# A change to a kernel

A Trainium2 kernel in raw Bass. Each change is traced through the code before it is run; then its result is given, and at the end why.

## The inputs

The reference program's inputs, by name, type and shape:

~~~text
x: float32 [2, 1024, 256]
ctx_1024: float32 [2, 77, 256]
L0_attn_g1: float32 [256]
L0_attn_Wq: float32 [1024, 256]
L0_attn_Wkv: float32 [128, 256]
L0_attn_Wout: float32 [256, 1024]
L0_attn_g2: float32 [256]
L0_xattn_W_q: float32 [256, 256]
L0_xattn_b_q: float32 [256]
L0_xattn_W_k: float32 [256, 256]
L0_xattn_b_k: float32 [256]
L0_xattn_W_v: float32 [256, 256]
L0_xattn_b_v: float32 [256]
L0_xattn_W_out: float32 [256, 256]
L0_xattn_b_out: float32 [256]
L0_ffn_w_router: float32 [256, 4]
L0_ffn_w_v: float32 [4, 256, 2048]
L0_ffn_w_proj: float32 [4, 1024, 256]
~~~

## The kernel

This version passes the check below. Parts that the changes do not touch are left out, as marked.

~~~python
import itertools
from contextlib import ExitStack
import concourse.bass as bass
from concourse import mybir
F32 = mybir.dt.float32
F32R = mybir.dt.float32r
I32 = mybir.dt.int32
ACT = mybir.ActivationFunctionType
ALU = mybir.AluOpType
AX = mybir.AxisListType
P = 128
BATCH, SEQ, DIM = 2, 1024, 256
TOKENS = BATCH * SEQ
TILES = TOKENS // P
TPB = SEQ // P
CH = DIM // P
HEADS, DH = 16, 64
GROUPS = 4
HPG = HEADS // GROUPS
QKV = HEADS * DH + 2 * DH
NQ = 3
QB = QKV // NQ
CTX, CPAD = 77, 80
XH, XD = 16, 16
HK = XH * CPAD
HKC = HK // P
HALF = HKC // CH
SB = 4 * CTX
EXP, HID = 4, 1024
SORTED = TOKENS // P + EXP - 1
ROW = DIM + 1
EPS = 1e-5
SIM_SCALE = 16.0
RING = 4
KV = TPB + 2
XS = 4
WB = 3
STAGES = [
    ("heads_out", 3, -1, 0.00), ("probs_turn", 0, -3, 0.02), ("probs_turn", 1, -3, 0.04),
    ("q_norm", 0, 1, 0.05), ("probs_turn", 2, -3, 0.07), ("z2_turn", 0, -2, 0.08),
    ("out_turn", 0, -1, 0.10), ("q_high", 0, 1, 0.11), ("out_turn", 1, -1, 0.12), ("q_low", 0, 1, 0.16),
    ("probs_v", 0, -3, 0.22), ("xq", 0, -2, 0.23), ("norm_x", 0, 2, 0.24), ("heads_out", 0, 0, 0.26),
    ("out_proj", 0, -1, 0.28), ("z_turn", 0, 2, 0.34),
    ("xo_turn", 0, -3, 0.41), ("q_turn", 0, 1, 0.38),
    ("scores", 0, -2, 0.42), ("q_turn", 1, 1, 0.43), ("scores", 1, -2, 0.46), ("xa_norm", 0, -1, 0.45),
    ("q_turn", 2, 1, 0.47), ("scores", 2, -2, 0.50), ("q_turn", 3, 1, 0.51), ("heads_out", 1, 0, 0.51),
    ("scores", 3, -2, 0.54), ("q_turn", 4, 1, 0.55), ("x1_stats", 0, -1, 0.56), ("qkv", 0, 2, 0.58),
    ("xattn_out", 0, -3, 0.61), ("qkv", 1, 2, 0.62), ("probs_exp", 0, -2, 0.64), ("qkv", 2, 2, 0.66),
    ("z2_norm", 0, -1, 0.68), ("probs_sum", 0, -2, 0.69), ("qkv_squares", 0, 2, 0.72),
    ("x2_logits", 0, -3, 0.74), ("heads_out", 2, 0, 0.76), ("qkv_sums", 0, 2, 0.78),
]
X_PARTS = [(0, 2), (2, TPB), (TPB, TILES)]
ONCE = [("kv", 0, -2, 6, 0), ("kv", 1, -2, 6, 0), ("kv", 2, -2, 7, 0), ("kv", 3, -2, 7, 0),
        ("stats", 1, -2, 7, 0), ("blocks", 0, -1, 7, 0), ("stats", 2, 3, 3, 0), ("blocks", 0, 4, 3, 1)]
ONCE += [("v_turn", n, slot, 5 + n, b) for b, slot in ((0, 0), (1, 5)) for n in range(3)]
READER = {
    "kv": ["dve"] * 4, "z_turn": ["act"], "qkv": ["act"] * 3, "q_turn": ["act"] * 5,
    "heads_out": ["dve"] * 4, "out_turn": ["act"] * 2, "out_proj": ["dve"], "z2_turn": ["act"],
    "xq": ["act"], "scores": ["dve"] * 4, "probs_turn": ["act"] * 3, "probs_v": ["dve"], "xo_turn": ["act"],
    "xattn_out": ["dve"], "v_turn": ["act"] * 3,
}
LN = 4
AHEAD = 3
LATER = {"pe": 0, "dve": 2, "act": 3, "pool": 3}
AT_THE_END = {"xattn_out": 0.61, "x2_logits": 0.74}
UNITS = 2 * EXP * CH
EARLY = [("weights_high", 0, TILES, 6), ("weights_high", 1, TILES, 6), ("weights_low", 0, TILES, 7),
# ... lines 68 to 71 left out
EARLY_UNITS = 8
RAW = 4
IDLE_POSITIONS = 8
MIN_POSITIONS = 8
FIRST_SLOT, LAST_SLOT = -2, TILES - 1 + 3
def plan_steps():
    steps, start = [], []
    for t in range(TILES):
        for g in range(GROUPS):
            start.append(len(steps))
            steps += [(t, g, j) for j in range(t % TPB + 1)]
    start.append(len(steps))
    return steps, start
def plan_side(start, freed):
    positions, side = [], []
    counts = {e: sum(1 for q, _ in freed if q == e) for e in ("act", "dve")}
    def fill(name, part):
        if name not in READER:
            return None
        e = READER[name][part]
        counts[e] += 1
        freed.append((e, counts[e]))
        return len(freed) - 1
    for slot in range(FIRST_SLOT, LAST_SLOT + 1):
        if 0 <= slot < TILES:
            own = range(start[GROUPS * slot], start[GROUPS * (slot + 1)])
            ks = []
            most = len(own) - AHEAD
            for n, k in enumerate(own[:most]):
                ks += [k] + [None] * (max(most, MIN_POSITIONS - AHEAD) * (n + 1) // most - len(ks) - 1)
            ks += own[most:]
        else:
            ks = [None] * IDLE_POSITIONS
        here = [[] for _ in ks]
        placed = []
        for name, part, shift, at in STAGES:
            n = int(at * len(ks))
            if name == "heads_out" and shift == 0 and 0 <= slot < TILES:
                n = max(n, ks.index(start[GROUPS * slot + part + 1] - 1) + 1)
            if slot > TILES and name in AT_THE_END:
                at = AT_THE_END[name]
                n = int(at * len(ks))
            placed.append((n, at, name, part, slot + shift))
        for n, at, name, part, t in sorted(placed):
            if not 0 <= t < TILES:
                continue
            here[n].append((name, part, t))
        for name, n, its_slot, at in EARLY:
            if slot == its_slot:
                here[at].append((name, n, TILES))
        for name, n, its_slot, at, b in ONCE:
            if slot == its_slot:
                here[at].append((name, n, b))
        if slot == -1:
            ks += [None] * max(LATER.values())
            here += [[] for _ in range(max(LATER.values()))]
        positions += ks
        side += [[(name, part, t, fill(name, part)) for name, part, t in stages] for stages in here]
    return positions, side
def build(nc, x, wqkv_t, wout_t, g1, g2, ctx_t, xwq_t, xwk_t, xwv_t, xwout_t, biases, xbout,
          wr_t, w_v, w_proj, out):
    steps, group_start = plan_steps()
    N_STEPS = len(steps)
    freed = []
    positions, side = plan_side(group_start, freed)
    group_end = {group_start[n + 1] - 1: n for n in range(len(group_start) - 1)}
    job_of = {(name, part, t): job for here in side for name, part, t, job in here}
    N_SIDE = len(freed)
    x_rows = x.rearrange("(t p) d -> p t d", p=P)
    with ExitStack() as keep:
        def sem(name):
            return keep.enter_context(nc.semaphore(name))
        def sb(ctx, name, shape, dt=F32):
            return ctx.enter_context(nc.sbuf_tensor(name, shape, dt))
# ... lines 146 to 153 left out
        ident = sb(keep, "ident", [P, P])
# ... lines 155 to 161 left out
        early = ExitStack()
# ... lines 163 to 166 left out
        ss = sb(early, "ss", [P, HEADS + 2])
        ssc = sb(early, "ssc", [P, HEADS + 2])
        qn = sb(early, "qn", [P, HEADS + 2, DH])
        qhl = sb(early, "qhl", [P, HEADS + 2, 2, DH], F32R)
        kdup = sb(early, "kdup", [P, 2, 2, DH])
        qT = [sb(early, f"qT{n}", [P, HEADS, P], F32R) for n in range(2)]
        kT = sb(early, "kT", [P, KV, 2, P], F32R)
        vhi = sb(early, "vhi", [P, KV, DH + 2], F32R)
        vlo = sb(early, "vlo", [P, KV, DH + 2], F32R)
# ... lines 176 to 180 left out
        own = sb(early, "own", [P, 8, CPAD])
# ... lines 182 to 187 left out
        on = [sb(early, f"on{n}", [P, HEADS * DH]) for n in range(2)]
# ... lines 189 to 253 left out
        S = [keep.enter_context(nc.psum_tensor(f"S{n}", [P, 512], F32)) for n in range(AHEAD)]
        O = [keep.enter_context(nc.psum_tensor(f"O{n}", [P, 512], F32)) for n in range(2)]
        W = [keep.enter_context(nc.psum_tensor(f"W{n}", [P, 512], F32)) for n in range(WB)]
        HT = [W[2], S[2]]
        sorted_rows = nc.dram_tensor("sorted_rows", [SORTED * P, ROW], F32, kind="Internal").ap()
        x_in = [sem(f"x_in{n}") for n in range(len(X_PARTS))]
        w_in = sem("w_in")
# ... lines 261 to 266 left out
        side_ready = sem("side_ready")
        act_freed = sem("act_freed")
        dve_freed = sem("dve_freed")
# ... lines 270 to 279 left out
        ss_ready = sem("ss_ready")
        ssc_ready = sem("ssc_ready")
        rn_ready = sem("rn_ready")
        qhi_ready = sem("qhi_ready")
        qlo_ready = sem("qlo_ready")
        kdup_ready = sem("kdup_ready")
        v_ready = sem("v_ready")
        s_ready = sem("s_ready")
        p_ready = sem("p_ready")
# ... lines 289 to 292 left out
        pv_done = sem("pv_done")
# ... lines 294 to 297 left out
        qn_ready = sem("qn_ready")
# ... lines 299 to 341 left out
        def freed_wait(eng, job):
            if job >= WB:
                who, n = freed[job - WB]
                eng.wait_ge(act_freed if who == "act" else dve_freed, n)
        def store(pool, n):
            pool.wait_ge(res_ready, n + 1)
            pool.indirect_dma_start(out=out, out_offset=bass.IndirectOffsetOnAxis(
                ap=xs[:, n % XS, DIM:ROW].bitcast(I32), axis=0), in_=res[:, n % 2, :], in_offset=None,
                bounds_check=TOKENS - 1, oob_is_err=False).then_inc(stored[n % 2], 16)
        def program(engine):
            for n in range(len(positions) + LATER[engine]):
                k = positions[n] if n < len(positions) else None
                m = n - LATER[engine]
                yield k, side[m] if m >= 0 else []
        def on_diagonal(k):
            return steps[k][2] == steps[k][0] % TPB
        diagonals = list(itertools.accumulate(int(on_diagonal(k)) for k in range(N_STEPS)))
        def ph_wait(eng, k):
            if on_diagonal(k):
                eng.wait_ge(ph_by_dve, diagonals[k])
            else:
                eng.wait_ge(ph_by_act, k + 1 - diagonals[k])
        def freed_count(name, part, t):
            return freed[job_of[name, part, t]][1]
        def job_count(name, part, t):
            return job_of[name, part, t] + 1
        @block.sync
        def _(sp):
            def load_x(n):
                lo, hi = X_PARTS[n]
                sp.dma_start(xall[:, lo:hi, 0:DIM], x_rows[:, lo:hi, :]).then_inc(x_in[n], 16)
            load_x(0)
            sp.dma_start(wk[:], xwk_t.rearrange("(c p) n -> p c n", p=P)).then_inc(kv_in, 16)
            sp.dma_start(wv[:], xwv_t.rearrange("(c p) n -> p c n", p=P)).then_inc(kv_in, 16)
            sp.dma_start(ctxs[:], ctx_t.rearrange("(c p) n -> p c n", p=P)).then_inc(kv_in, 16)
            sp.dma_start(bcol[:], biases).then_inc(kv_in, 16)
            load_x(1)
            sp.dma_start(wq2[:], xwq_t.rearrange("(c p) n -> p c n", p=P)).then_inc(wk_in, 16)
            sp.dma_start(wo2[:], xwout_t.rearrange("(c p) n -> p c n", p=P)).then_inc(wk_in, 16)
            sp.dma_start(wout[:], wout_t.rearrange("(c p) n -> p c n", p=P)).then_inc(wo_in, 16)
            sp.dma_start(g2b[:], g2.rearrange("(a n) -> a n", a=1).broadcast_to([P, DIM])).then_inc(rows_in, 16)
            sp.dma_start(boutb[:], xbout.rearrange("(a n) -> a n", a=1).broadcast_to([P, DIM])).then_inc(rows_in, 16)
            sp.dma_start(wrb[:], wr_t.rearrange("(a e) n -> a e n", a=1).broadcast_to([P, EXP, DIM])).then_inc(rows_in, 16)
            load_x(2)
            sp.wait_ge(x_in[2], 16)
            sp.wait_ge(consts, 10)
            for n in range(SORTED):
                sp.dma_start(sorted_rows[n * P:(n + 1) * P, :], pad_row[:]).then_inc(pad_out, 16)
            sp.wait_ge(pv_done, N_STEPS)
            sp.wait_ge(v_ready, 2 * TILES)
            for n in range(UNITS):
                e, c, a = n // (2 * CH), n // 2 % CH, n % 2
                if n >= RAW:
                    sp.wait_ge(wlo_ready, n - RAW + 1)
                sp.dma_start(raw[:, n % RAW, :], w_v[e, c * P:(c + 1) * P, a * HID:(a + 1) * HID])\
                    .then_inc(raw_in[n % RAW], 16)
                if RAW <= n + 1 < RAW + EXP:
                    e = n + 1 - RAW
                    sp.dma_start(wps[:, e], w_proj[e].rearrange("(c p) n -> p c n", p=P)).then_inc(ffn_w, 16)
            sp.wait_ge(scattered, 16 * TILES)
            for n in range(SORTED):
                if n >= XS:
                    sp.wait_ge(stored[(n - XS) % 2], 16 * ((n - XS) // 2 + 1))
                sp.dma_start(xs[:, n % XS, :], sorted_rows[n * P:(n + 1) * P, :]).then_inc(xs_in[n % XS], 16)
        @block.gpsimd
        def _(pool):
# ... lines 408 to 428 left out
            def roots_of_x(n):
                lo, hi = X_PARTS[n]
                pool.wait_ge(stats_in, n + 1)
                nc.gpsimd.tensor_tensor(rstd[:, lo:hi], rin[:, lo:hi], half[:, 0:hi - lo], ALU.pow).then_inc(rstd_ok, 1)
            roots_of_x(0)
            n_root = 0
            def root():
                nonlocal n_root
                n_root += 1
                pool.wait_ge(ln_step, n_root)
                nc.gpsimd.tensor_tensor(rs2[:, n_root % LN, :], ri2[:, n_root % LN, :], half[:, 0:1], ALU.pow).then_inc(ln_root, 1)
            for k, stages in program("pool"):
# ... lines 441 to 445 left out
                for name, part, t, job in stages:
                    if name == "stats":
                        roots_of_x(part)
                    elif name == "qkv_sums":
                        pool.wait_ge(ssc_ready, t + 1)
                        if t >= 1:
                            pool.wait_ge(qn_ready, t)
                        nc.gpsimd.tensor_tensor(rn[:, 0:HEADS + 1], ssc[:, 0:HEADS + 1], half[:, 0:HEADS + 1],
                                                ALU.pow).then_inc(rn_ready, 1)
                    elif name == "q_low":
                        pool.wait_ge(qhi_ready, t + 1)
                        pool.wait_ge(qlo_ready, t + 1)
                        if t >= KV:
                            pool.wait_ge(pv_done, group_start[GROUPS * TPB * ((t - KV) // TPB + 1)])
                        vs = t % KV
                        nc.gpsimd.tensor_copy(vhi[:, vs, 0:DH], qhl[:, HEADS + 1, 0, :].bitcast(F32)).then_inc(v_ready, 1)
                        nc.gpsimd.tensor_copy(vlo[:, vs, 0:DH], qhl[:, HEADS + 1, 1, :].bitcast(F32)).then_inc(v_ready, 1)
                    elif name == "out_proj":
                        root()
                    elif name == "xa_norm":
                        pool.wait_ge(rows_in, 48)
                        pool.wait_ge(xa_ready, t + 1)
                        nc.gpsimd.tensor_tensor(xa[:], xa[:], g2b[:], ALU.mult).then_inc(xa_step, 1)
                        pool.wait_ge(xa_step, t + 1)
                        nc.gpsimd.tensor_tensor(xall[:, t, 0:DIM], xall[:, t, 0:DIM], xa[:], ALU.add)\
# ... lines 471 to 496 left out
        @block.scalar
        def _(act):
            def carry_off(G_):
                act.wait_ge(pv_done, group_start[G_ + 1])
                if G_ >= 2:
                    act.wait_ge(rl_ready, G_ - 1)
                nc.scalar.copy(oT[0:DH + 1, G_ % 2, :], O[G_ % 2][0:DH + 1, :]).then_inc(ot_ready, 1)
            def weights_high(n):
                act.wait_ge(raw_in[n % RAW], 16 * (n // RAW + 1))
                nc.scalar.copy(whl[:, n, 0, :], raw[:, n % RAW, :]).then_inc(whi_ready, 1)
            act.dma_start(g1c[:], g1).then_inc(w_in, 16)
            act.dma_start(wqkv[:], wqkv_t.rearrange("(c p) n -> p c n", p=P)).then_inc(w_in, 16)
            for n, (k, stages) in enumerate(program("act")):
# ... lines 510 to 522 left out
                for name, part, t, job in stages:
# ... lines 524 to 528 left out
                    elif name == "qkv":
                        act.wait_ge(side_ready, job + 1)
                        if t >= 1 and part == 0:
                            act.wait_ge(qn_ready, t)
                            act.wait_ge(sq_ready, t)
                        nc.scalar.copy(qraw[:, part * QB:(part + 1) * QB], W[job % WB][:, 0:QB]).then_inc(act_freed, 1)
                    elif name == "qkv_squares":
                        act.wait_ge(act_freed, freed_count("qkv", 2, t))
                        if t >= 1:
                            act.wait_ge(ss_ready, t)
                        nc.scalar.activation(sq[:], qraw[:], ACT.Square).then_inc(sq_ready, 1)
                    elif name == "q_high":
                        act.wait_ge(qn_ready, t + 1)
                        if t >= 1:
                            act.wait_ge(side_ready, job_count("q_turn", 4, t - 1))
                            act.wait_ge(v_ready, 2 * t)
                            act.wait_ge(kdup_ready, 2 * t)
                        nc.scalar.copy(qhl[:, :, 0, :], qn[:]).then_inc(qhi_ready, 1)
                    elif name == "q_turn" and part < 4:
                        act.wait_ge(side_ready, job + 1)
                        if t >= 2:
                            act.wait_ge(s_ready, group_start[GROUPS * (t - 1)])
                        nc.scalar.copy(qT[t % 2][:, 4 * part:4 * part + 4, :].rearrange("p h q -> p (h q)"),
                                       W[job % WB][:]).then_inc(act_freed, 1)
                    elif name == "q_turn" and part == 4:
                        act.wait_ge(side_ready, job + 1)
                        if t >= KV:
                            act.wait_ge(s_ready, group_start[GROUPS * TPB * ((t - KV) // TPB + 1)])
                        nc.scalar.copy(kT[:, t % KV].rearrange("p a k -> p (a k)"), W[job % WB][:, 0:2 * P])\
                            .then_inc(act_freed, 1)
                    elif name == "out_turn":
                        act.wait_ge(side_ready, job + 1)
                        if t >= 1 and part == 0:
                            act.wait_ge(side_ready, job_count("out_proj", 0, t - 1))
                        nc.scalar.copy(onT[:, 4 * part:4 * part + 4, :].rearrange("p c q -> p (c q)"), W[job % WB][:])\
                            .then_inc(act_freed, 1)
                    elif name == "z2_turn":
                        act.wait_ge(side_ready, job + 1)
# ... lines 567 to 592 left out
                    elif name == "probs_turn":
                        act.wait_ge(side_ready, job + 1)
                        if t >= 1 and part == 0:
                            act.wait_ge(side_ready, job_count("probs_v", 0, t - 1))
                        c = min(4, HKC - 4 * part)
                        nc.scalar.copy(pT[:, 4 * part:4 * part + c, :].rearrange("p c q -> p (c q)"),
                                       W[job % WB][:, 0:c * P]).then_inc(act_freed, 1)
            act.wait_ge(act_freed, max(n for e, n in freed if e == "act"))
            act.wait_ge(pe_ready, TILES)
            act.wait_ge(qhi_ready, TILES)
            act.sem_inc(act_done, 1)
            act.wait_ge(logit_ready, TILES)
            act.wait_ge(pe_done, 1)
# ... lines 606 to 608 left out
            def rows_high(n):
                act.wait_ge(f_turn, n + 1)
                if n >= 1:
                    act.wait_ge(up_ready, 2 * n)
                nc.scalar.copy(fzh[:].rearrange("p c n -> p (c n)"), W[0][:, 0:DIM]).then_inc(fzh_ready, 1)
            def hidden_out(n):
                for c in range(2):
                    act.wait_ge(h_turned, 2 * n + c + 1)
                    if n >= 1 and c == 0:
                        act.wait_ge(down_ready, n)
                    nc.scalar.copy(hT[:, 4 * c:4 * c + 4, :].rearrange("p c q -> p (c q)"), HT[c][:]).then_inc(hT_ready, 1)
# ... lines 620 to 632 left out
        def _(dve):
# ... lines 634 to 636 left out
            def own_step(ins):
                nonlocal n_self
                n_self += 1
                ins.then_inc(ln_self, 1)
                dve.wait_ge(ln_self, n_self)
            def root_of(src):
                nonlocal n_ln
                n_ln += 1
                n = n_ln % LN
                own_step(nc.vector.bn_stats(st2[:], src))
                own_step(nc.vector.bn_aggr(mv2[:, n, :], st2[:]))
                if n_ln > LN:
                    dve.wait_ge(ln_root, n_ln - LN)
                nc.vector.tensor_scalar(ri2[:, n, :], mv2[:, n, 1:2], EPS, None, ALU.add).then_inc(ln_step, 1)
            def normed(out_, src):
                nonlocal n_used
                n_used += 1
                dve.wait_ge(ln_root, n_used)
                return nc.vector.tensor_scalar(out_, src, mv2[:, n_used % LN, 0:1], rs2[:, n_used % LN, :],
                                               ALU.subtract, ALU.mult)
            def weights_low(n):
                dve.wait_ge(whi_ready, n + 1)
                nc.vector.tensor_tensor(whl[:, n, 1, :], raw[:, n % RAW, :], whl[:, n, 0, :].bitcast(F32),
                                        ALU.subtract).then_inc(wlo_ready, 1)
# ... lines 661 to 666 left out
            def statistics(n):
                lo, hi = X_PARTS[n]
                dve.wait_ge(x_in[n], 16)
                for t in range(lo, hi):
                    nc.vector.bn_stats(stat[:, t, :], xall[:, t, 0:DIM]).then_inc(stats_ok, 1)
                for t in range(lo, hi):
                    dve.wait_ge(stats_ok, t + lo + 1)
                    nc.vector.bn_aggr(mv[:, t, :], stat[:, t, :]).then_inc(stats_ok, 1)
                dve.wait_ge(stats_ok, 2 * hi)
                nc.vector.tensor_scalar(rin[:, lo:hi], mv[:, lo:hi, 1], 1.0 + EPS, EPS * EPS, ALU.mult, ALU.add)\
                    .then_inc(stats_in, 1)
            def blocks(b):
                for m in range(CH):
                    for dst, src in ((kbd, m), (vbd, CH + m)):
                        nc.vector.tensor_tensor(dst[:, b, m], own[:], kvT[:, src, b, :].unsqueeze(1).broadcast_to([P, 8, CPAD]),
                                                ALU.mult).then_inc(bd_ready, 1)
# ... lines 683 to 689 left out
            for k, stages in program("dve"):
# ... lines 691 to 704 left out
                for name, part, t, job in stages:
# ... lines 706 to 722 left out
                    elif name == "qkv_sums":
# ... lines 724 to 729 left out
                        if t >= 1:
                            dve.wait_ge(rn_ready, t)
                        nc.vector.tensor_tensor(ssc[:], ss[:], floor[:], ALU.max).then_inc(ssc_ready, 1)
                    elif name == "q_norm":
                        dve.wait_ge(rn_ready, t + 1)
                        if t >= 1:
                            dve.wait_ge(qhi_ready, t)
                            dve.wait_ge(qlo_ready, t)
                        nc.vector.tensor_tensor(qn[:], qraw[:].rearrange("p (h d) -> p h d", d=DH),
                                                rn[:].unsqueeze(2).broadcast_to([P, HEADS + 2, DH]), ALU.mult)\
                            .then_inc(qn_ready, 1)
                    elif name == "q_low":
                        dve.wait_ge(qhi_ready, t + 1)
                        nc.vector.tensor_tensor(qhl[:, :, 1, :], qn[:], qhl[:, :, 0, :].bitcast(F32), ALU.subtract)\
                            .then_inc(qlo_ready, 1)
                        dve.wait_ge(qlo_ready, t + 1)
                        for n in range(2):
                            nc.vector.tensor_copy(kdup[:, n], qhl[:, HEADS, n, :].bitcast(F32).unsqueeze(1).broadcast_to([P, 2, DH]))\
                                .then_inc(kdup_ready, 1)
                    elif name == "heads_out":
                        dve.wait_ge(side_ready, job + 1)
                        src = W[job % WB][:, 0:HPG * (DH + 1)].rearrange("p (h d) -> p h d", d=DH + 1)
                        if part > 0 or t > 0:
                            dve.wait_ge(dve_freed, freed_count("heads_out", (part - 1) % GROUPS, t if part else t - 1))
                        nc.vector.reciprocal(rl[:], src[:, :, DH]).then_inc(rl_ready, 1)
                        dve.wait_ge(rl_ready, GROUPS * t + part + 1)
                        if t >= 2 and part == 0:
                            dve.wait_ge(side_ready, job_count("out_turn", 1, t - 2))
                        nc.vector.tensor_tensor(
                            on[t % 2][:, part * DIM:(part + 1) * DIM].rearrange("p (h d) -> p h d", d=DH),
                            src[:, :, 0:DH], rl[:].unsqueeze(2).broadcast_to([P, HPG, DH]), ALU.mult)\
                            .then_inc(dve_freed, 1)
                    elif name == "out_proj":
                        dve.wait_ge(side_ready, job + 1)
                        if t >= 1:
                            dve.wait_ge(xa_ready, t)
                        nc.vector.tensor_copy(xc[:], W[job % WB][:, 0:DIM]).then_inc(dve_freed, 1)
                        dve.wait_ge(dve_freed, freed[job][1])
                        root_of(xc[:])
# ... lines 769 to 826 left out
            def r(ins):
                nonlocal n_r
                n_r += 1
                ins.then_inc(route, 1)
                dve.wait_ge(route, n_r)
# ... lines 832 to 875 left out
            def f(ins):
                nonlocal n_f
                n_f += 1
                ins.then_inc(f_self, 1)
                dve.wait_ge(f_self, n_f)
            for n in range(EARLY_UNITS, UNITS):
                weights_low(n)
            def norm_rows(n):
                src = xs[:, n % XS, 0:DIM]
                dve.wait_ge(xs_in[n % XS], 16 * (n // XS + 1))
                f(nc.vector.bn_stats(fst[:], src))
                f(nc.vector.bn_aggr(fmv[:], fst[:]))
                nc.vector.tensor_scalar(fri[:], fmv[:, 1:2], EPS, None, ALU.add).then_inc(f_step, 1)
                dve.wait_ge(f_root, n + 1)
                if n >= 1:
                    dve.wait_ge(f_turn, n)
                nc.vector.tensor_scalar(fz[:], src, fmv[:, 0:1], frs[:], ALU.subtract, ALU.mult).then_inc(fz_ready, 1)
            def rows_low(n):
                dve.wait_ge(fzh_ready, n + 1)
                nc.vector.tensor_tensor(fzl[:].rearrange("p c n -> p (c n)"), W[0][:, 0:DIM],
                                        fzh[:].rearrange("p c n -> p (c n)").bitcast(F32), ALU.subtract)\
                    .then_inc(fzT_ready, 1)
            def add_rows(n):
                dve.wait_ge(down_ready, n + 1)
                if n >= 2:
                    dve.wait_ge(stored[n % 2], 16 * (n // 2))
                nc.vector.tensor_tensor(res[:, n % 2, :], xs[:, n % XS, 0:DIM], W[1][:, 0:DIM], ALU.add)\
                    .then_inc(res_ready, 1)
# ... lines 904 to 919 left out
        def _(pe):
            pe.wait_ge(consts, 10)
            def scores_of(k):
                t, g, j = steps[k]
                if k >= AHEAD:
                    pe.wait_ge(p_ready, k - AHEAD + 1)
                if g == 0 and j == 0:
                    pe.wait_ge(act_freed, freed_count("q_turn", 4, t))
                ks = (t - t % TPB + j) % KV
                q = qT[t % 2][:, HPG * g:HPG * (g + 1), :].rearrange("p h q -> p (h q)")
                nc.tensor.matmul(S[k % AHEAD][:], kT[:, ks, 0, :], q, start=True, stop=False)
                nc.tensor.matmul(S[k % AHEAD][:], kT[:, ks, 1, :], q, start=False, stop=True).then_inc(s_ready, 1)
            def values_of(k):
                t, g, j = steps[k]
                G_ = GROUPS * t + g
                o = O[G_ % 2][0:DH + 1, :]
                if j == 0:
                    if G_ >= 2:
                        pe.wait_ge(ot_ready, G_ - 1)
                    if g == 0:
                        pe.wait_ge(dconst, 7)
                        pe.wait_ge(v_ready, 2 * (t + 1))
                vs = (t - t % TPB + j) % KV
                last = j == t % TPB
                ph_wait(pe, k)
                nc.tensor.matmul(o, vhi[:, vs, 0:DH + 1], ph[:, k % RING, :], start=j == 0, stop=False)
                nc.tensor.matmul(o, vlo[:, vs, 0:DH + 1], ph[:, k % RING, :], start=False, stop=False)
                pe.wait_ge(pl_ready, k + 1)
                nc.tensor.matmul(o, vhi[:, vs, 0:DH + 1], pl[:, k % RING, :], start=False, stop=last).then_inc(pv_done, 1)
            for k, stages in program("pe"):
                if k == 0:
                    for n in range(AHEAD):
                        scores_of(n)
                if k is not None:
                    values_of(k)
                    if k + AHEAD < N_STEPS:
                        scores_of(k + AHEAD)
                for name, part, t, job in stages:
                    b = t // TPB
# ... lines 959 to 986 left out
                                                  start=c == 0, stop=c == CH - 1)
                        mm.then_inc(side_ready, 1)
                    elif name == "q_turn":
                        pe.wait_ge(qlo_ready, t + 1)
                        pe.wait_ge(kdup_ready, 2 * (t + 1))
                        freed_wait(pe, job)
                        for h in range(4 if part < 4 else 2):
                            src = qhl[:, 4 * part + h].bitcast(F32) if part < 4 else kdup[:, h]
                            mm = nc.tensor.transpose(W[job % WB][:, h * P:(h + 1) * P], src.rearrange("p a d -> p (a d)"),
                                                     ident[:])
                        mm.then_inc(side_ready, 1)
                    elif name == "heads_out":
                        pe.wait_ge(ot_ready, GROUPS * t + part + 1)
                        freed_wait(pe, job)
                        for h in range(HPG):
# ... lines 1002 to 1082 left out
            def turn_rows(n):
                pe.wait_ge(fz_ready, n + 1)
                if n >= 1:
                    pe.wait_ge(fzT_ready, n)
                for c in range(CH):
                    mm = nc.tensor.transpose(W[0][:, c * P:(c + 1) * P], fz[:, c * P:(c + 1) * P], ident[:])
                mm.then_inc(f_turn, 1)
# ... lines 1090 to 1104 left out
            def turn_hidden(n):
                pe.wait_ge(h_ready, 2 * n + 2)
                for q in range(2):
                    if n >= 1:
                        pe.wait_ge(hT_ready, 2 * (n - 1) + q + 1)
                    for c in range(4):
                        mm = nc.tensor.transpose(HT[q][:, c * P:(c + 1) * P],
                                                 gate[:, n % 2, (4 * q + c) * P:(4 * q + c + 1) * P], ident[:])
                    mm.then_inc(h_turned, 1)
            def down(n, expert):
                if n >= 1:
                    pe.wait_ge(res_ready, n)
                flat = wps[:].rearrange("p e c n -> p (e c n)")
                for c in range(HID // P):
                    if c % 4 == 0:
                        pe.wait_ge(hT_ready, 2 * n + c // 4 + 1)
                    at = expert * (HID // P * DIM) + c * DIM
                    mm = nc.tensor.matmul(W[1][:, 0:DIM], hT[:, c, :], flat[:, bass.ds(at, DIM)],
                                          start=c == 0, stop=c == HID // P - 1)
                mm.then_inc(down_ready, 1)
# ... lines 1125 to 1136 left out
ONEHOT_STEPS = 10
ROUTE_STEPS = 34
def kernel(**inputs):
# ... lines 1140 to 1163 left out
    for name, a in arrays.items():
        a = np.ascontiguousarray(a)
        feed[f"in_{name}"] = a
        args[name] = nc.dram_tensor(f"in_{name}", a.shape, mybir.dt.from_np(a.dtype), kind="ExternalInput").ap()
    out = nc.dram_tensor("out_0", (TOKENS, DIM), F32, kind="ExternalOutput").ap()
# ... lines 1169 to 1172 left out
~~~

## The check

Each version is built for the chip and then run in the instruction-level simulator with its race detector on. The run must end, and the outputs must be finite and agree with the reference within bounds. A version can fail by a data race, a semaphore race, a deadlock, NaN or inf, wrong values, a read of memory that it has not written, or a refusal by the build. The simulator fills memory that was never written with NaN and refuses most reads of bytes that still belong to an earlier tile.

## Change 1, to the kernel above

~~~diff
--- before.py
+++ after.py
@@ -31,20 +31,21 @@
 ROW = DIM + 1
 EPS = 1e-5
 SIM_SCALE = 16.0
-RING = 4
+RING = 6
 KV = TPB + 2
 XS = 4
-WB = 3
+WB = 2
 STAGES = [
     ("heads_out", 3, -1, 0.00), ("probs_turn", 0, -3, 0.02), ("probs_turn", 1, -3, 0.04),
     ("q_norm", 0, 1, 0.05), ("probs_turn", 2, -3, 0.07), ("z2_turn", 0, -2, 0.08),
-    ("out_turn", 0, -1, 0.10), ("q_high", 0, 1, 0.11), ("out_turn", 1, -1, 0.12), ("q_low", 0, 1, 0.16),
+    ("out_turn", 0, -1, 0.10), ("k_double", 0, 1, 0.08), ("out_turn", 1, -1, 0.12), ("v_parts", 0, 1, 0.16),
     ("probs_v", 0, -3, 0.22), ("xq", 0, -2, 0.23), ("norm_x", 0, 2, 0.24), ("heads_out", 0, 0, 0.26),
-    ("out_proj", 0, -1, 0.28), ("z_turn", 0, 2, 0.34),
-    ("xo_turn", 0, -3, 0.41), ("q_turn", 0, 1, 0.38),
-    ("scores", 0, -2, 0.42), ("q_turn", 1, 1, 0.43), ("scores", 1, -2, 0.46), ("xa_norm", 0, -1, 0.45),
-    ("q_turn", 2, 1, 0.47), ("scores", 2, -2, 0.50), ("q_turn", 3, 1, 0.51), ("heads_out", 1, 0, 0.51),
-    ("scores", 3, -2, 0.54), ("q_turn", 4, 1, 0.55), ("x1_stats", 0, -1, 0.56), ("qkv", 0, 2, 0.58),
+    ("out_proj", 0, -1, 0.28), ("z_turn", 0, 2, 0.34), ("q_turn", 0, 1, 0.30), ("q_low", 0, 1, 0.36), ("q_turn", 1, 1, 0.38),
+    ("q_low", 1, 1, 0.44), ("q_turn", 2, 1, 0.49), ("q_low", 2, 1, 0.55),
+    ("xo_turn", 0, -3, 0.41),
+    ("scores", 0, -2, 0.42), ("scores", 1, -2, 0.46), ("xa_norm", 0, -1, 0.45),
+    ("scores", 2, -2, 0.50), ("heads_out", 1, 0, 0.51),
+    ("scores", 3, -2, 0.54), ("x1_stats", 0, -1, 0.56), ("qkv", 0, 2, 0.58),
     ("xattn_out", 0, -3, 0.61), ("qkv", 1, 2, 0.62), ("probs_exp", 0, -2, 0.64), ("qkv", 2, 2, 0.66),
     ("z2_norm", 0, -1, 0.68), ("probs_sum", 0, -2, 0.69), ("qkv_squares", 0, 2, 0.72),
     ("x2_logits", 0, -3, 0.74), ("heads_out", 2, 0, 0.76), ("qkv_sums", 0, 2, 0.78),
@@ -54,14 +55,14 @@
         ("stats", 1, -2, 7, 0), ("blocks", 0, -1, 7, 0), ("stats", 2, 3, 3, 0), ("blocks", 0, 4, 3, 1)]
 ONCE += [("v_turn", n, slot, 5 + n, b) for b, slot in ((0, 0), (1, 5)) for n in range(3)]
 READER = {
-    "kv": ["dve"] * 4, "z_turn": ["act"], "qkv": ["act"] * 3, "q_turn": ["act"] * 5,
+    "kv": ["dve"] * 4, "z_turn": ["act"], "qkv": ["act"] * 3, "q_turn": ["dve"] * 3,
     "heads_out": ["dve"] * 4, "out_turn": ["act"] * 2, "out_proj": ["dve"], "z2_turn": ["act"],
     "xq": ["act"], "scores": ["dve"] * 4, "probs_turn": ["act"] * 3, "probs_v": ["dve"], "xo_turn": ["act"],
     "xattn_out": ["dve"], "v_turn": ["act"] * 3,
 }
 LN = 4
-AHEAD = 3
-LATER = {"pe": 0, "dve": 2, "act": 3, "pool": 3}
+AHEAD = 4
+LATER = {"pe": 0, "dve": 3, "act": 4, "pool": 4}
 AT_THE_END = {"xattn_out": 0.61, "x2_logits": 0.74}
 UNITS = 2 * EXP * CH
 EARLY = [("weights_high", 0, TILES, 6), ("weights_high", 1, TILES, 6), ("weights_low", 0, TILES, 7),
@@ -77,29 +78,41 @@
 def plan_steps():
     steps, start = [], []
     for t in range(TILES):
-        for g in range(GROUPS):
-            start.append(len(steps))
-            steps += [(t, g, j) for j in range(t % TPB + 1)]
+        start.append(len(steps))
+        for g in range(0, GROUPS, 2):
+            steps += [(t, g + s, j) for j in range(t % TPB + 1) for s in range(2)]
     start.append(len(steps))
     return steps, start
+def last_step(start, t, g):
+    return start[t] + (g // 2 + 1) * 2 * (t % TPB + 1) - 2 + g % 2
 def plan_side(start, freed):
     positions, side = [], []
     counts = {e: sum(1 for q, _ in freed if q == e) for e in ("act", "dve")}
-    def fill(name, part):
+    turned = {}
+    def fill(name, part, t):
+        if name == "q_low":
+            counts["dve"] += 1
+            freed[turned[part, t]] = ("dve", counts["dve"])
         if name not in READER:
             return None
+        if name == "q_turn":
+            turned[part, t] = len(freed)
+            freed.append(None)
+            return len(freed) - 1
         e = READER[name][part]
         counts[e] += 1
         freed.append((e, counts[e]))
         return len(freed) - 1
     for slot in range(FIRST_SLOT, LAST_SLOT + 1):
         if 0 <= slot < TILES:
-            own = range(start[GROUPS * slot], start[GROUPS * (slot + 1)])
+            own = range(start[slot], start[slot + 1])
             ks = []
             most = len(own) - AHEAD
             for n, k in enumerate(own[:most]):
                 ks += [k] + [None] * (max(most, MIN_POSITIONS - AHEAD) * (n + 1) // most - len(ks) - 1)
-            ks += own[most:]
+            if most <= 0:
+                ks = [None] * MIN_POSITIONS
+            ks += own[max(most, 0):]
         else:
             ks = [None] * IDLE_POSITIONS
         here = [[] for _ in ks]
@@ -107,7 +120,7 @@
         for name, part, shift, at in STAGES:
             n = int(at * len(ks))
             if name == "heads_out" and shift == 0 and 0 <= slot < TILES:
-                n = max(n, ks.index(start[GROUPS * slot + part + 1] - 1) + 1)
+                n = max(n, ks.index(last_step(start, slot, part)) + 1)
             if slot > TILES and name in AT_THE_END:
                 at = AT_THE_END[name]
                 n = int(at * len(ks))
@@ -126,15 +139,16 @@
             ks += [None] * max(LATER.values())
             here += [[] for _ in range(max(LATER.values()))]
         positions += ks
-        side += [[(name, part, t, fill(name, part)) for name, part, t in stages] for stages in here]
+        side += [[(name, part, t, fill(name, part, t)) for name, part, t in stages] for stages in here]
     return positions, side
 def build(nc, x, wqkv_t, wout_t, g1, g2, ctx_t, xwq_t, xwk_t, xwv_t, xwout_t, biases, xbout,
           wr_t, w_v, w_proj, out):
-    steps, group_start = plan_steps()
+    steps, tile_start = plan_steps()
     N_STEPS = len(steps)
     freed = []
-    positions, side = plan_side(group_start, freed)
-    group_end = {group_start[n + 1] - 1: n for n in range(len(group_start) - 1)}
+    positions, side = plan_side(tile_start, freed)
+    group_end = {last_step(tile_start, t, g): GROUPS * t + g for t in range(TILES) for g in range(GROUPS)}
+    group_last = {n: k for k, n in group_end.items()}
     job_of = {(name, part, t): job for here in side for name, part, t, job in here}
     N_SIDE = len(freed)
     x_rows = x.rearrange("(t p) d -> p t d", p=P)
@@ -167,9 +181,9 @@
         ss = sb(early, "ss", [P, HEADS + 2])
         ssc = sb(early, "ssc", [P, HEADS + 2])
         qn = sb(early, "qn", [P, HEADS + 2, DH])
-        qhl = sb(early, "qhl", [P, HEADS + 2, 2, DH], F32R)
-        kdup = sb(early, "kdup", [P, 2, 2, DH])
-        qT = [sb(early, f"qT{n}", [P, HEADS, P], F32R) for n in range(2)]
+        kdup = sb(early, "kdup", [P, 2, DH])
+        qTh = [sb(early, f"qTh{n}", [P, HEADS // 2, P], F32R) for n in range(2)]
+        qTl = [sb(early, f"qTl{n}", [P, HEADS // 2, P], F32R) for n in range(2)]
         kT = sb(early, "kT", [P, KV, 2, P], F32R)
         vhi = sb(early, "vhi", [P, KV, DH + 2], F32R)
         vlo = sb(early, "vlo", [P, KV, DH + 2], F32R)
@@ -254,7 +268,7 @@
         S = [keep.enter_context(nc.psum_tensor(f"S{n}", [P, 512], F32)) for n in range(AHEAD)]
         O = [keep.enter_context(nc.psum_tensor(f"O{n}", [P, 512], F32)) for n in range(2)]
         W = [keep.enter_context(nc.psum_tensor(f"W{n}", [P, 512], F32)) for n in range(WB)]
-        HT = [W[2], S[2]]
+        HT = [S[2], S[3]]
         sorted_rows = nc.dram_tensor("sorted_rows", [SORTED * P, ROW], F32, kind="Internal").ap()
         x_in = [sem(f"x_in{n}") for n in range(len(X_PARTS))]
         w_in = sem("w_in")
@@ -280,8 +294,7 @@
         ss_ready = sem("ss_ready")
         ssc_ready = sem("ssc_ready")
         rn_ready = sem("rn_ready")
-        qhi_ready = sem("qhi_ready")
-        qlo_ready = sem("qlo_ready")
+        qth_ready = sem("qth_ready")
         kdup_ready = sem("kdup_ready")
         v_ready = sem("v_ready")
         s_ready = sem("s_ready")
@@ -452,14 +465,15 @@
                             pool.wait_ge(qn_ready, t)
                         nc.gpsimd.tensor_tensor(rn[:, 0:HEADS + 1], ssc[:, 0:HEADS + 1], half[:, 0:HEADS + 1],
                                                 ALU.pow).then_inc(rn_ready, 1)
-                    elif name == "q_low":
-                        pool.wait_ge(qhi_ready, t + 1)
-                        pool.wait_ge(qlo_ready, t + 1)
+                    elif name == "v_parts":
+                        pool.wait_ge(qn_ready, t + 1)
                         if t >= KV:
-                            pool.wait_ge(pv_done, group_start[GROUPS * TPB * ((t - KV) // TPB + 1)])
+                            pool.wait_ge(pv_done, tile_start[TPB * ((t - KV) // TPB + 1)])
                         vs = t % KV
-                        nc.gpsimd.tensor_copy(vhi[:, vs, 0:DH], qhl[:, HEADS + 1, 0, :].bitcast(F32)).then_inc(v_ready, 1)
-                        nc.gpsimd.tensor_copy(vlo[:, vs, 0:DH], qhl[:, HEADS + 1, 1, :].bitcast(F32)).then_inc(v_ready, 1)
+                        nc.gpsimd.tensor_copy(vhi[:, vs, 0:DH], qn[:, HEADS + 1, :]).then_inc(v_ready, 1)
+                        pool.wait_ge(v_ready, 2 * t + 1)
+                        nc.gpsimd.tensor_tensor(vlo[:, vs, 0:DH], qn[:, HEADS + 1, :], vhi[:, vs, 0:DH].bitcast(F32),
+                                                ALU.subtract).then_inc(v_ready, 1)
                     elif name == "out_proj":
                         root()
                     elif name == "xa_norm":
@@ -497,7 +511,7 @@
         @block.scalar
         def _(act):
             def carry_off(G_):
-                act.wait_ge(pv_done, group_start[G_ + 1])
+                act.wait_ge(pv_done, group_last[G_] + 1)
                 if G_ >= 2:
                     act.wait_ge(rl_ready, G_ - 1)
                 nc.scalar.copy(oT[0:DH + 1, G_ % 2, :], O[G_ % 2][0:DH + 1, :]).then_inc(ot_ready, 1)
@@ -537,25 +551,17 @@
                         if t >= 1:
                             act.wait_ge(ss_ready, t)
                         nc.scalar.activation(sq[:], qraw[:], ACT.Square).then_inc(sq_ready, 1)
-                    elif name == "q_high":
-                        act.wait_ge(qn_ready, t + 1)
-                        if t >= 1:
-                            act.wait_ge(side_ready, job_count("q_turn", 4, t - 1))
-                            act.wait_ge(v_ready, 2 * t)
-                            act.wait_ge(kdup_ready, 2 * t)
-                        nc.scalar.copy(qhl[:, :, 0, :], qn[:]).then_inc(qhi_ready, 1)
-                    elif name == "q_turn" and part < 4:
+                    elif name == "q_turn" and part < 2:
                         act.wait_ge(side_ready, job + 1)
                         if t >= 2:
-                            act.wait_ge(s_ready, group_start[GROUPS * (t - 1)])
-                        nc.scalar.copy(qT[t % 2][:, 4 * part:4 * part + 4, :].rearrange("p h q -> p (h q)"),
-                                       W[job % WB][:]).then_inc(act_freed, 1)
-                    elif name == "q_turn" and part == 4:
+                            act.wait_ge(s_ready, tile_start[t - 1])
+                        nc.scalar.copy(qTh[t % 2][:, 4 * part:4 * part + 4, :].rearrange("p h q -> p (h q)"),
+                                       W[job % WB][:]).then_inc(qth_ready, 1)
+                    elif name == "q_turn" and part == 2:
                         act.wait_ge(side_ready, job + 1)
                         if t >= KV:
-                            act.wait_ge(s_ready, group_start[GROUPS * TPB * ((t - KV) // TPB + 1)])
-                        nc.scalar.copy(kT[:, t % KV].rearrange("p a k -> p (a k)"), W[job % WB][:, 0:2 * P])\
-                            .then_inc(act_freed, 1)
+                            act.wait_ge(s_ready, tile_start[TPB * ((t - KV) // TPB + 1)])
+                        nc.scalar.copy(kT[:, t % KV, 0, :], W[job % WB][:, 0:P]).then_inc(qth_ready, 1)
                     elif name == "out_turn":
                         act.wait_ge(side_ready, job + 1)
                         if t >= 1 and part == 0:
@@ -599,7 +605,7 @@
                                        W[job % WB][:, 0:c * P]).then_inc(act_freed, 1)
             act.wait_ge(act_freed, max(n for e, n in freed if e == "act"))
             act.wait_ge(pe_ready, TILES)
-            act.wait_ge(qhi_ready, TILES)
+            act.wait_ge(qth_ready, 3 * TILES)
             act.sem_inc(act_done, 1)
             act.wait_ge(logit_ready, TILES)
             act.wait_ge(pe_done, 1)
@@ -733,19 +739,25 @@
                     elif name == "q_norm":
                         dve.wait_ge(rn_ready, t + 1)
                         if t >= 1:
-                            dve.wait_ge(qhi_ready, t)
-                            dve.wait_ge(qlo_ready, t)
+                            dve.wait_ge(side_ready, job_count("q_turn", 2, t - 1))
+                            dve.wait_ge(v_ready, 2 * t)
                         nc.vector.tensor_tensor(qn[:], qraw[:].rearrange("p (h d) -> p h d", d=DH),
                                                 rn[:].unsqueeze(2).broadcast_to([P, HEADS + 2, DH]), ALU.mult)\
                             .then_inc(qn_ready, 1)
+                    elif name == "k_double":
+                        dve.wait_ge(qn_ready, t + 1)
+                        nc.vector.tensor_copy(kdup[:], qn[:, HEADS, :].unsqueeze(1).broadcast_to([P, 2, DH])).then_inc(kdup_ready, 1)
                     elif name == "q_low":
-                        dve.wait_ge(qhi_ready, t + 1)
-                        nc.vector.tensor_tensor(qhl[:, :, 1, :], qn[:], qhl[:, :, 0, :].bitcast(F32), ALU.subtract)\
-                            .then_inc(qlo_ready, 1)
-                        dve.wait_ge(qlo_ready, t + 1)
-                        for n in range(2):
-                            nc.vector.tensor_copy(kdup[:, n], qhl[:, HEADS, n, :].bitcast(F32).unsqueeze(1).broadcast_to([P, 2, DH]))\
-                                .then_inc(kdup_ready, 1)
+                        turn = job_of["q_turn", part, t]
+                        dve.wait_ge(qth_ready, 3 * t + part + 1)
+                        if part < 2:
+                            nc.vector.tensor_tensor(
+                                qTl[t % 2][:, 4 * part:4 * part + 4, :].rearrange("p h q -> p (h q)"), W[turn % WB][:],
+                                qTh[t % 2][:, 4 * part:4 * part + 4, :].rearrange("p h q -> p (h q)").bitcast(F32),
+                                ALU.subtract).then_inc(dve_freed, 1)
+                        else:
+                            nc.vector.tensor_tensor(kT[:, t % KV, 1, :], W[turn % WB][:, 0:P],
+                                                    kT[:, t % KV, 0, :].bitcast(F32), ALU.subtract).then_inc(dve_freed, 1)
                     elif name == "heads_out":
                         dve.wait_ge(side_ready, job + 1)
                         src = W[job % WB][:, 0:HPG * (DH + 1)].rearrange("p (h d) -> p h d", d=DH + 1)
@@ -756,7 +768,7 @@
                         if t >= 2 and part == 0:
                             dve.wait_ge(side_ready, job_count("out_turn", 1, t - 2))
                         nc.vector.tensor_tensor(
-                            on[t % 2][:, part * DIM:(part + 1) * DIM].rearrange("p (h d) -> p h d", d=DH),
+                            on[t % 2][:].rearrange("p (c s d) -> p c s d", s=2, d=DH)[:, 4 * (part // 2):4 * (part // 2) + 4, part % 2, :],
                             src[:, :, 0:DH], rl[:].unsqueeze(2).broadcast_to([P, HPG, DH]), ALU.mult)\
                             .then_inc(dve_freed, 1)
                     elif name == "out_proj":
@@ -922,13 +934,18 @@
             def scores_of(k):
                 t, g, j = steps[k]
                 if k >= AHEAD:
-                    pe.wait_ge(p_ready, k - AHEAD + 1)
+                    pe.wait_ge(p_ready, k - AHEAD + 2)
                 if g == 0 and j == 0:
-                    pe.wait_ge(act_freed, freed_count("q_turn", 4, t))
+                    pe.wait_ge(dve_freed, freed_count("q_turn", 2, t))
                 ks = (t - t % TPB + j) % KV
-                q = qT[t % 2][:, HPG * g:HPG * (g + 1), :].rearrange("p h q -> p (h q)")
-                nc.tensor.matmul(S[k % AHEAD][:], kT[:, ks, 0, :], q, start=True, stop=False)
-                nc.tensor.matmul(S[k % AHEAD][:], kT[:, ks, 1, :], q, start=False, stop=True).then_inc(s_ready, 1)
+                for n, (a, q) in enumerate(((0, qTh), (0, qTl), (1, qTh))):
+                    for half_ in range(2):
+                        rows = slice(DH * half_, DH * (half_ + 1))
+                        mm = nc.tensor.matmul(S[(k + half_) % AHEAD][:], kT[rows, ks, a, :],
+                                              q[t % 2][rows, 2 * g:2 * g + 4, :].rearrange("p h q -> p (h q)"),
+                                              start=n == 0, stop=n == 2)
+                        if n == 2:
+                            mm.then_inc(s_ready, 1)
             def values_of(k):
                 t, g, j = steps[k]
                 G_ = GROUPS * t + g
@@ -946,13 +963,13 @@
                 nc.tensor.matmul(o, vlo[:, vs, 0:DH + 1], ph[:, k % RING, :], start=False, stop=False)
                 pe.wait_ge(pl_ready, k + 1)
                 nc.tensor.matmul(o, vhi[:, vs, 0:DH + 1], pl[:, k % RING, :], start=False, stop=last).then_inc(pv_done, 1)
-            for k, stages in program("pe"):
-                if k == 0:
-                    for n in range(AHEAD):
+            for at, (k, stages) in enumerate(program("pe")):
+                if at == positions.index(0) - MIN_POSITIONS:
+                    for n in range(0, AHEAD, 2):
                         scores_of(n)
                 if k is not None:
                     values_of(k)
-                    if k + AHEAD < N_STEPS:
+                    if k % 2 == 0 and k + AHEAD < N_STEPS:
                         scores_of(k + AHEAD)
                 for name, part, t, job in stages:
                     b = t // TPB
@@ -987,13 +1004,13 @@
                                                   start=c == 0, stop=c == CH - 1)
                         mm.then_inc(side_ready, 1)
                     elif name == "q_turn":
-                        pe.wait_ge(qlo_ready, t + 1)
-                        pe.wait_ge(kdup_ready, 2 * (t + 1))
-                        freed_wait(pe, job)
-                        for h in range(4 if part < 4 else 2):
-                            src = qhl[:, 4 * part + h].bitcast(F32) if part < 4 else kdup[:, h]
-                            mm = nc.tensor.transpose(W[job % WB][:, h * P:(h + 1) * P], src.rearrange("p a d -> p (a d)"),
-                                                     ident[:])
+                        pe.wait_ge(qn_ready, t + 1)
+                        if part == 2:
+                            pe.wait_ge(kdup_ready, t + 1)
+                        freed_wait(pe, job)
+                        for c in range(4 if part < 2 else 1):
+                            src = qn[:, 2 * (4 * part + c):2 * (4 * part + c) + 2, :] if part < 2 else kdup[:]
+                            mm = nc.tensor.transpose(W[job % WB][:, c * P:(c + 1) * P], src.rearrange("p h d -> p (h d)"), ident[:])
                         mm.then_inc(side_ready, 1)
                     elif name == "heads_out":
                         pe.wait_ge(ot_ready, GROUPS * t + part + 1)
~~~

### Trace

1. Hunks in diff order.
 - Constants: RING 4 to 6, WB 3 to 2, AHEAD 3 to 4, LATER 3/4/4. STAGES gains k_double, v_parts and q_low 0..2; q_turn falls from 5 parts to 3, with READER "dve".
 - plan_steps interleaves two groups; last_step is new. plan_side's `fill` sets the freeing of a q_turn job when q_low is planned.
 - SBUF: qhl goes, kdup shrinks, qT becomes qTh and qTl. PSUM: S has 4 banks, W has 2, HT = S[2], S[3].
 - Semaphores: qhi_ready and qlo_ready become qth_ready.
 - Pool: v_parts writes vhi and vlo from qn. ACT: carry_off uses group_last; q_turn copies to qTh and kT. DVE: q_norm waits, k_double, q_low, new `on` column order.
 - PE: scores_of writes a pair of S banks from 64-row halves; issue moves to even k; q_turn transposes qn and kdup.

2. PSUM space. S 4 + O 2 + W 2 = 8 banks of 512 fp32 each, the eight 2 KiB banks per partition that the Trainium skill's PSUM page gives. This fits exactly.

3. SBUF growth. qhl frees 18*2*64*4 = 9216 bytes and kdup 512. qT was 2*16*128*4 = 16384; qTh and qTl together are 4*8*128*4 = 16384. RING adds two slots to ph and pl. Their declarations are left out, so the total cannot be formed; the visible growth is small.

4. Pair scores. Step k even writes S[k % 4] from rows 0:64 and S[(k+1) % 4] from rows 64:128. Does any row-tile pair share a bank? k = 0 gives banks 0 and 1, k = 2 gives 2 and 3, k = 4 gives 0 and 1 again. Concurrent halves target different banks. The refill waits for `p_ready` at k-4+2, so k = 4 waits for 2: both earlier steps consumed. Each bank has its own start flag at n == 0. Closed.

5. v_parts and k_double operands. vhi is written from qn after `qn_ready`, and `pool.wait_ge(v_ready, 2 * t + 1)` orders the following subtraction. kdup is written after qn_ready and PE waits `kdup_ready, t + 1`. The next q_norm waits for q_turn part 2 of t-1, which follows the reads of qn and kdup, and for v_ready 2t. All operands are SBUF for Pool; q_low on DVE has one PSUM input and one SBUF input. Legal.

6. Counting of dve_freed. `fill` adds one at q_low in side order, and DVE executes in that order with one `dve_freed` increment per q_low. freed[turned] is therefore the right target. The remaining question is whether DVE can always reach q_low while PE waits for it.

7. Length of the slots. Tile 0 has 4 steps, most = 0, so ks is 8 None plus 4: 12 positions. Tile 1 has 8 steps (k = 4..11), most = 4, max(4, 8-4) = 4: no None, 8 positions. Tile 2 has 12 steps (k = 12..23), 12 positions.

8. First scores. positions.index(0): slot -2 has 8, slot -1 has 8 + 4, slot 0 starts at 20 with 8 None, so 28. PE issues steps 0 to 3 at position 20. The wait is for q_low 2 of t = 0, in slot -1 at int(.55*8) = 4, position 12. Reached earlier in the plan. scores_of(4) for tile 1 comes at k = 0, index 8 of slot 0; q_low 2 of tile 1 is at int(.55*12) = 6, and tile 0's heads_out entries fall at 9 or later. No cycle there.

9. Slot 1, tile 1. Steps for tile 2 begin at k = 12. PE runs `if k % 2 == 0 and k + AHEAD < N_STEPS: scores_of(k + AHEAD)`, so scores_of(12) is issued at k = 8, index 4 of slot 1, before the side stages of index 4. steps[12] = (2, 0, 0), so `pe.wait_ge(dve_freed, freed_count("q_turn", 2, t))` with t = 2 waits for q_low part 2 of tile 2.
 That stage lies in slot 1 at int(.55*8) = 4. heads_out part 1 of tile 1 has int(.51*8) = 4 and last_step(start, 1, 1) = 4 + 4 - 2 + 1 = 7, index 3, plus 1 = 4. Both are at index 4.

10. What does DVE do first at index 4? `sorted(placed)` orders by n and then at: heads_out 1 (.51) precedes q_low 2 (.55). DVE at heads_out runs `dve.wait_ge(side_ready, job + 1)`. The side_ready increment for that job is PE's heads_out transpose in the side stages of index 4, which come after scores_of(12) in PE's program. So PE waits in scores_of(12) for q_low 2; q_low 2 is behind DVE's heads_out 1; heads_out 1 waits for a PE instruction behind scores_of(12). PE's waits and instructions stand in one stream, as do DVE's, so neither side can skip. DVE's lag of 3 positions changes only where it waits, not its order. The cycle is closed by printed lines.

11. Could the dve_freed target be met by other increments? The target is the planned count that includes heads_out 1 and then q_low 2. DVE's own increments are the only ones counted for it, so no.

12. A second instance, from WB = 2, in slot 2. q_turn 2 (.49*12 = 5) is job j, scores 2 (.50, n = 6) is j+1, heads_out 1 (.51, n = 6) is j+2. freed_wait(j+2) looks at freed[j], which is q_low 2 (.55, n = 6), after heads_out 1 on DVE. DVE waits there for j+2's side_ready. This is the same kind of cycle, later. Likewise, q_turn 1, heads_out 0, scores 0 puts scores 0 before q_low 1; the scores wait lines are left out, so it is not needed.

13. Ranking. The slot 1 cycle is met first and holds on every schedule, since it comes from program orders and counts alone. No race or unwritten read found in the printed lines comes before it. The forecast is that the run stops with PE and DVE waiting on each other, around the scores of tile 2.

Verdict before the run: it deadlocks (chance of passing: 3 in 100).

### Result

The version deadlocked.

~~~text
DeadlockException: Deadlock detected!
simulate(): machine quiescent with 19 timeline(s) still parked — deadlock:
  Core 0: DVE waits for PE, PE waits for DVE.
  Core 0: DVE is stuck at I-3504 (EventSemaphore, just before kernel.py:766): side_ready (Sem110) is 37 and must be >= 38. PE I-7232 (Matmult, kernel.py:1019) would add 1, but comes 10 instructions after I-7221, where PE is stuck; 388 more instructions would add to it.
  Core 0: PE is stuck at I-7221 (Matmult, kernel.py:944): dve_freed (Sem112) is 18 and must be >= 20. DVE I-3507 (TensorTensor, kernel.py:770) would add 1, but c
~~~

## Trying a fix

Steps 9 and 10 found it: PE in scores_of(12) needs dve_freed 20 but sees 18, while DVE in heads_out needs side_ready 38 but sees 37. Step 12's WB = 2 cases come from the same late q_low entries. Each q_low must directly follow its q_turn, before index 4.

~~~diff
--- before.py
+++ after.py
@@ -41,6 +41,6 @@
     ("out_turn", 0, -1, 0.10), ("k_double", 0, 1, 0.08), ("out_turn", 1, -1, 0.12), ("v_parts", 0, 1, 0.16),
     ("probs_v", 0, -3, 0.22), ("xq", 0, -2, 0.23), ("norm_x", 0, 2, 0.24), ("heads_out", 0, 0, 0.26),
-    ("out_proj", 0, -1, 0.28), ("z_turn", 0, 2, 0.34), ("q_turn", 0, 1, 0.30), ("q_low", 0, 1, 0.36), ("q_turn", 1, 1, 0.38),
-    ("q_low", 1, 1, 0.44), ("q_turn", 2, 1, 0.49), ("q_low", 2, 1, 0.55),
+    ("out_proj", 0, -1, 0.28), ("z_turn", 0, 2, 0.34), ("q_turn", 0, 1, 0.30), ("q_low", 0, 1, 0.31), ("q_turn", 1, 1, 0.38),
+    ("q_low", 1, 1, 0.39), ("q_turn", 2, 1, 0.47), ("q_low", 2, 1, 0.48),
     ("xo_turn", 0, -3, 0.41),
     ("scores", 0, -2, 0.42), ("scores", 1, -2, 0.46), ("xa_norm", 0, -1, 0.45),
~~~

At every slot length from 8 to 32, each q_turn and its q_low share one index with no W job between them. In slot 1, q_low 2 falls at int(0.48 * 8) = 3, before scores_of(12) at index 4, and ACT's four-position lag reaches only step 11. Counts follow the plan and no buffer grows. The remaining risk is in the left-out carry_off placement, the memory reuse after the early buffers, or a later race that the deadlock hid. Chance of passing: 71 in 100.

The patched version passed the check.

The run confirms that the deadlock is gone and that no later fault shows in the simulator; the patched version was not run on a chip. The patch cures the plan's cycle and gives up the planned gap between each `q_turn` and its `q_low`. "Each q_low must directly follow its q_turn, before index 4" is too strong: with `WB` = 2 one W job may lie between, and in slot 1, with `q_turn` 2 at index 3, the printed lines ask only that `q_low` 2 precede `heads_out` 1.

## Why change 1 failed

Each engine meets its waits in program order, so an increment planned after a stage that needs work behind the wait can never arrive. The rule comes from the code's two instruction streams and its counts.

Before the change, `q_turn` 4 was freed by ACT in its own stage, at index 4 of slot 1, and the next tile's scores were issued one index later. A chip would hang too; the Trainium skill's page on debugging hangs names unsatisfiable semaphore waits as a cause.

The trace in hindsight. The forecast was right. Steps 9 and 10 decided it, with step 7 giving the 8 positions. Step 12's second cycle recounts correctly: in slot 2 the order is `q_turn` 2, `scores` 2, `heads_out` 1, `scores` 3, `q_low` 2, so `freed_wait` of `heads_out` 1 looks at `q_low` 2. It was not run alone, because slot 1 stopped first. The patched version does not have it, since `q_low` 2 follows `q_turn` 2 at index 5. Step 4's "both earlier steps consumed" rests on left-out `p_ready` increments, step 3 on left-out declarations, and step 12 sets aside left-out scores waits. The pass fits the first two but does not show the left-out lines.

To carry over. When the freeing of a buffer moves to another engine, place each wait and its freeing increment in both engines' program order at every slot length that occurs, and check that nothing ahead of the increment waits for work behind the wait.
